# A change to a kernel

A Trainium2 kernel in Tile. Each change is traced through the code before it is run; then its result is given, and at the end why.

## The inputs

From the reference program:

~~~python
kernel_name = 'mk_xattn_ffn_d2_seqx_r4_8e1316'
~~~

The reference program's inputs, by name, type and shape:

~~~text
x: float32 [16, 112, 256]
ctx_1024: float32 [16, 375, 256]
mask_1x1xSxS2_ff0: float32 [1, 1, 112, 375]
mask_BxS_bk1: bool [16, 112]
L0_xattn_wq: float32 [256, 256]
L0_xattn_wk: float32 [256, 256]
L0_xattn_wv: float32 [256, 256]
L0_xattn_wo: float32 [256, 256]
L0_ffn_wr: float32 [8, 256]
L0_ffn_w1: float32 [8, 256, 1024]
L0_ffn_b1: float32 [8, 1024]
L0_ffn_w2: float32 [8, 1024, 256]
L0_ffn_b2: float32 [8, 256]
L1_ffn_gate_w: float32 [256, 8]
L1_ffn_w1: float32 [8, 256, 1024]
L1_ffn_w2: float32 [8, 1024, 256]
L1_ffn_w3: float32 [8, 256, 1024]
~~~

## The kernel

This version passes the check below. Parts that the changes do not touch are left out, as marked.

~~~python
from contextlib import ExitStack
import concourse.bass as bass
import concourse.tile as tile
from concourse import mybir
from concourse.masks import make_identity
from concourse._compat import with_exitstack
F32 = mybir.dt.float32
I32 = mybir.dt.int32
U32 = mybir.dt.uint32
U8 = mybir.dt.uint8
AF = mybir.ActivationFunctionType
ALU = mybir.AluOpType
AX = mybir.AxisListType
PSUM = bass.MemoryType.PSUM
DRAM = bass.MemoryType.DRAM
B, S, S2, D = 16, 112, 375, 256
H, HD = 16, 16
E, F = 8, 1024
KC = D // 128
FC = F // 128
NK, KT = 3, 125
T = B * S
TOP_K = 2
CAP = max(8, int(max(1, T * TOP_K // E) * 1.25))
NJ = CAP // S
ROWS = E * CAP
FULL = T
# ... lines 28 to 34 stand in the diff
JITTER2 = 0.02
assert CAP == NJ * S and S2 == NK * KT and CAP1 == 5 * ST and (FULL - CAP1) % (3 * ST) == 0
@with_exitstack
def xattn_ffn_kernel(ctx: ExitStack, tc: tile.TileContext, a: dict, out: bass.AP):
    nc = tc.nc
    const = ctx.enter_context(tc.tile_pool(name="const", bufs=1))
    dram = ctx.enter_context(tc.tile_pool(name="dram", bufs=1, space=DRAM))
    wpool = ctx.enter_context(tc.tile_pool(name="wpool", bufs=2))
    small = ctx.enter_context(tc.tile_pool(name="small", bufs=2))
    ident = const.tile([128, 128], F32, name="ident")
    make_identity(nc, ident)
    ones = const.tile([S, S], F32, name="ones")
    nc.gpsimd.memset(ones, 1.0)
    before = const.tile([S, S], F32, name="before")
    nc.gpsimd.affine_select(
        out=before, in_=ones, pattern=[[1, S]], compare_op=ALU.is_gt, fill=0.0, base=0, channel_multiplier=-1
    )
    iota8 = const.tile([S, E], F32, name="iota8")
# ... lines 53 to 66 stand in the diff
    bias1 = const.tile([S, B], F32, name="bias1")
    wrT = const.tile([128, KC, E], F32, name="wrT")
    gw = const.tile([128, KC, E], F32, name="gw")
    b1T = const.tile([128, E, FC], F32, name="b1T")
    mults = const.tile([S, B, TOP_K], F32, name="mults")
    dest1 = const.tile([S, B, TOP_K], I32, name="dest1")
    macc1 = const.tile([S, B + 1, E], F32, name="macc1")
    nc.gpsimd.memset(macc1[:, 0, :], 0.0)
    most = const.tile([1, 1], I32, name="most")
    def w_in(src, e, name, pool=wpool):
        t = pool.tile([128, KC, F], F32, tag="w", name=f"{name}_{e}")
        nc.sync.dma_start(out=t, in_=src[e].rearrange("(k p) f -> p k f", p=128))
        return t
    def w_out(src, e, name, pool=wpool):
# ... lines 81 to 86 stand in the diff
        nc.vector.bn_aggr(out=mv[:, j, :], in_=st)
    def rstd_of(mv, n):
        v = small.tile([S, n], F32, tag=f"var{n}", name="var")
        nc.vector.tensor_scalar(v, mv[:, :, 1], EPS, None, ALU.add)
        r = small.tile([S, n], F32, tag=f"rstd{n}", name="rstd")
        nc.vector.tensor_scalar(r.bitcast(I32), v.bitcast(I32), 1, None, ALU.arith_shift_right)
        nc.vector.tensor_scalar(r.bitcast(I32), r.bitcast(I32), -1.0, float(0x5F3759DF), ALU.mult, ALU.add)
        t = small.tile([S, n], F32, tag=f"newton{n}", name="newton")
        for _ in range(3):
            nc.gpsimd.tensor_tensor(t, r, r, ALU.mult)
            nc.gpsimd.tensor_tensor(t, t, v, ALU.mult)
            nc.gpsimd.tensor_scalar(t, t, -0.5, 1.5, ALU.mult, ALU.add)
# ... lines 99 to 106 stand in the diff
        for k in range(KC):
# ... lines 108 to 121 stand in the diff
            iota8.unsqueeze(1).unsqueeze(1).to_broadcast(full),
            num.unsqueeze(3).to_broadcast(full),
            ALU.is_equal,
# ... lines 125 to 131 stand in the diff
        return m
    def places(psum, tag, acc, t0, oh, m, n):
# ... lines 134 to 142 stand in the diff
    def scatter(name, slots, rows, src):
        inst = nc.gpsimd.indirect_dma_start(
            out=slots[:, :], out_offset=bass.IndirectOffsetOnAxis(ap=rows, axis=0), in_=src, in_offset=None
        ).ins
        if scattered[name]:
            tc.declare_no_dep(inst, group=name, reason="other rows")
# ... lines 149 to 159 stand in the diff
    c_T = [cpool.tile([128, KC, S2], F32, name=f"cT_{b}") for b in range(B)]
    with tc.tile_pool(name="aw", bufs=1) as aw, tc.tile_pool(name="ap", bufs=2) as ap, tc.tile_pool(
        name="ps_sc", bufs=4, space=PSUM
    ) as ps_sc, tc.tile_pool(name="ps_t", bufs=3, space=PSUM) as ps_t, tc.tile_pool(
        name="ps_av", bufs=1, space=PSUM
    ) as ps_av:
        wq = aw.tile([128, KC, D], F32, name="wq")
        wk = aw.tile([128, KC, D], F32, name="wk")
        wv = aw.tile([128, KC, D], F32, name="wv")
        wo = aw.tile([128, KC, D], F32, name="wo")
# ... lines 170 to 176 stand in the diff
            nc.sync.dma_start(out=c_nat[b], in_=a["ctx_1024"][b].rearrange("(c p) d -> p c d", p=KT))
        def load_x(b0, n):
            nc.sync.dma_start(out=x[:, b0 : b0 + n, :], in_=a["x"][b0 : b0 + n].rearrange("b s d -> s b d"))
        def load_w(q, t, n):
            q.dma_start(out=t, in_=a[f"L0_xattn_{n}"].rearrange("(k p) f -> p k f", p=128))
        load_c(0)
        load_w(nc.scalar, wk, "wk")
        load_x(0, 2)
        load_w(nc.scalar, wq, "wq")
        load_w(nc.sync, wv, "wv")
        nc.sync.dma_start(out=nmask, in_=a["mask_1x1xSxS2_ff0"][0, 0])
# ... lines 188 to 197 left out
        load_c(3)
        nc.sync.dma_start(out=wr_nat, in_=a["L0_ffn_wr"])
        nc.sync.dma_start(out=gw, in_=a["L1_ffn_gate_w"].rearrange("(k p) e -> p k e", p=128))
        nc.sync.dma_start(out=b1_nat, in_=a["L0_ffn_b1"].rearrange("e (k p) -> (e k) p", p=128))
        load_c(4)
        nc.sync.dma_start(out=mrow, in_=a["mask_BxS_bk1"])
        load_c(5)
        load_x(8, 4)
        for b in range(6, B):
            load_c(b)
# ... lines 208 to 223 stand in the diff
        band = ap.tile([128, 2, 4, HD], F32, tag="raw", name="band", bufs=1)
        nc.vector.tensor_copy(band, ident.rearrange("q (i p d) -> q p i d", i=4, p=2))
# ... lines 226 to 232 stand in the diff
            return ps_t.tile([128, 512], F32, tag="t", name=name)
        def context_T(b):
            for k in range(KC):
                ps = bank("ps_c")
                for c in range(NK):
                    nc.tensor.transpose(
                        ps[:, c * KT : (c + 1) * KT], c_nat[b][:, c, k * 128 : (k + 1) * 128], ident[:KT, :KT]
                    )
                if k:
                    nc.vector.tensor_copy(c_T[b][:, k, :], ps[:, :S2])
                else:
                    nc.scalar.copy(c_T[b][:, k, :], ps[:, :S2])
        def key_T(b, c):
            if c == 0:
                kTs[b] = ap.tile([128, KC, S2], F32, tag="kT", name="kT")
            ps = bank("ps_k")
            for k in range(KC):
                nc.tensor.matmul(
                    ps[:, :S2], wk[:, k, c * 128 : (c + 1) * 128], c_T[b][:, k, :], start=(k == 0), stop=(k == KC - 1)
                )
            nc.scalar.copy(kTs[b][:, c, :], ps[:, :S2])
# ... lines 254 to 268 left out
        def layer_norm1(g):
            mv = small.tile([S, QB, 2], F32, tag="mv1", name="mv1")
# ... lines 271 to 273 left out
        def normed1(g):
            mv, rstd = xn1[g]
# ... lines 276 to 285 left out
        def query_T(g):
            xnT = qTs[g]
            qT = qTs[g] = ap.tile([128, 2, KC, QB * S], F32, tag="qT", name="qT")
# ... lines 289 to 297 left out
            nc.vector.tensor_scalar(qT[:, 1], src, par[:, 1:2], None, ALU.mult)
        def queries_first(b):
            raw = raws.pop(b)
            ps = bank("ps_r")
            for n in range(NG):
                nc.tensor.transpose(ps[:S, n * 128 : (n + 1) * 128], raw[:, n, :], ident)
            src = ps[:S, :].rearrange("s (n i w) -> s n i w", n=NG, i=4)
            rs = small.tile([S, NG, 4, 1], F32, tag="rs", name="rs")
            nc.vector.reciprocal(rs, src[:, :, :, HD : HD + 1])
            o = ap.tile([S, NG, 4, HD], F32, tag="o", name="o", bufs=1)
            nc.vector.tensor_tensor(o, src[:, :, :, 0:HD], rs.to_broadcast([S, NG, 4, HD]), ALU.mult)
            raws[b] = o
        def heads_first(b):
            o = raws.pop(b).rearrange("s n i d -> s (n i d)")
            oTs[b] = ap.tile([128, KC, S], F32, tag="oT", name="oT", bufs=1)
            ps = bank("ps_u")
            for k in range(KC):
                nc.tensor.transpose(ps[:, k * S : (k + 1) * S], o[:, k * 128 : (k + 1) * 128], ident[:S, :S])
            nc.scalar.copy(oTs[b], ps[:, : KC * S].rearrange("p (k s) -> p k s", k=KC))
        def output(b):
            oT = oTs.pop(b)
            ps = bank("ps_o")
# ... lines 320 to 325 stand in the diff
        def normed2(b):
            mv, rstd = xn2[b]
            xn2[b] = normed(ap, mv, rstd, 0, x[:, b, :], "xn2", 6)
        def routing_T(b):
            xTs[b] = ap.tile([128, KC, S], F32, tag="xT", name="xT", bufs=1)
            ps = bank("ps_xT")
            for k in range(KC):
                nc.tensor.transpose(ps[:, k * S : (k + 1) * S], xn2[b][:, k * 128 : (k + 1) * 128], ident[:S, :S])
            nc.scalar.copy(xTs[b], ps[:, : KC * S].rearrange("p (k s) -> p k s", k=KC))
        def logits(b):
# ... lines 336 to 342 stand in the diff
                nc.tensor.matmul(ps[:S, :E], xT[:, k, :], wrT[:, k, :], start=(k == 0), stop=(k == KC - 1))
            nc.vector.tensor_copy(lgs[g][:, b - t0, :], ps[:S, :E])
# ... lines 345 to 371 stand in the diff
            qT, kT = qTs[b // QB], kTs[b]
            q0 = (b % QB) * S
            ps = []
            for i in range(4):
                r = slice(32 * i, 32 * i + 32)
                t = ps_sc.tile([S, S2], F32, tag="sc", name="ps_s")
                nc.tensor.matmul(t, qT[r, p, c, q0 : q0 + S], kT[r, c, :], start=True, stop=True)
                ps.append(t)
            return ps, small.tile([S, 4], F32, tag="nmx", name="nmx"), []
        def least(got, i):
            ps, nmx, ss = got
            s = ap.tile([S, S2], F32, tag="s", name="s", bufs=8)
            nc.vector.tensor_tensor_reduce(
                out=s, in0=ps[i], in1=nmask, scale=1.0, scalar=BIG, op0=ALU.add, op1=ALU.min,
                accum_out=nmx[:, i : i + 1],
            )
            ss.append(s)
        def exps(got, i):
            nc.scalar.activation(got[2][i], got[2][i], AF.Exp, bias=got[1][:, i : i + 1], scale=-1.0)
        def turn(k, got, c):
            pt = bank("ps_at")
            for i, s in enumerate(got[2]):
                nc.tensor.transpose(pt[:KT, i * S : (i + 1) * S], s[:, c * KT : (c + 1) * KT], ident[:S, :S])
            aT = ap.tile([KT, 4, S], F32, tag="aT", name="aT", bufs=4)
            src = pt[:KT, : 4 * S].rearrange("k (i s) -> k i s", i=4)
            if c == 1:
                nc.vector.tensor_copy(aT, src)
            else:
                nc.scalar.copy(aT, src)
            turned[k, c] = aT
        def weigh(k, c):
            b, n = divmod(k, NG)
            aT = turned.pop((k, c))
            if b not in avs:
                avs[b] = ps_av.tile([128, NG, S], F32, tag="av", name="av")
            for i in range(4):
                h = 8 * (n // 2) + 2 * i + n % 2
                nc.tensor.matmul(
                    avs[b][32 * i : 32 * i + 32, n, :],
                    vs[b % 2][:, c, h, :],
                    aT[:, i, :],
                    start=(c == 0),
                    stop=(c == NK - 1),
                )
            if n == NG - 1 and c == NK - 1:
                raws[b] = ap.tile([128, NG, S], F32, tag="raw", name="raw", bufs=1)
                nc.scalar.copy(raws[b], avs.pop(b))
        def small_T():
            mrow_f = ap.tile([B, S], F32, tag="raw", name="mrow_f", bufs=1)
# ... lines 421 to 427 stand in the diff
            nc.vector.tensor_copy(wrT, psr[:, : KC * E].rearrange("p (k e) -> p k e", e=E))
            psb = bank("psb")
            nc.tensor.transpose(psb[:, : E * FC], b1_nat, ident[: E * FC, : E * FC])
            nc.vector.tensor_copy(b1T, psb[:, : E * FC].rearrange("p (e k) -> p e k", k=FC))
        STEPS = NG * B
        beside = {}
        def put(step, place, f, *args):
            beside.setdefault((step, place), []).append((f, args))
        for b in range(B):
            if b:
                at = NG * (b - 1)
                put(at, 0, context_T, b)
                put(at + 1, 0, key_T, b, 0)
                put(at + 1, 2, value, b, 2, 1)
                put(at + 2, 0, key_T, b, 1)
                if b % QB == 0:
                    put(at - 3, 2, layer_norm1, b // QB)
                    put(at - 1, 0, normed1, b // QB)
                    put(at, 2, query_n, b // QB)
                    put(at + 3, 0, query_T, b // QB)
                put(at + 3, 1, value, b, 0, 2)
            at = NG * b
# ... lines 450 to 455 left out
        for g, (t0, n) in enumerate(GROUPS):
            at = NG * (t0 + n - 1) + 12
# ... lines 458 to 460 left out
        engines = {mybir.EngineType.PE, mybir.EngineType.Activation, mybir.EngineType.DVE}
        with tc.manual_schedule(engines=engines):
# ... lines 463 to 473 left out
            for step in range(max(at for at, _ in beside) + 1):
# ... lines 475 to 487 left out
                if now:
                    exps(got, 1)
                    least(got, 2)
                    least(got, 3)
                back = 2 <= step < STEPS + 2
                if back:
                    weigh(step - 2, 0)
                    weigh(step - 2, 1)
                if was:
                    turn(step - 1, was, 1)
                if now:
                    exps(got, 2)
                place(1)
                if now:
                    exps(got, 3)
                if back:
                    weigh(step - 2, 2)
                if was:
                    turn(step - 1, was, 2)
                place(2)
    HALVES = ((0, 3), (3, 2))
    with tc.tile_pool(name="fp", bufs=2) as fp, tc.tile_pool(name="fw", bufs=2) as fw, tc.tile_pool(name="ps_ft", bufs=2, space=PSUM) as ps_ft, tc.tile_pool(
# ... lines 510 to 516 stand in the diff
            after_scatters("xg", load)
# ... lines 518 to 523 stand in the diff
            for f in range(FC):
                ps = ps_fh.tile([128, 3 * S], F32, tag="h", name="ps_h")
                for k in range(KC):
                    nc.tensor.matmul(
                        ps[:, : nj * S],
                        w1[:, k, f * 128 : (f + 1) * 128],
                        xsT[:, k, j0 * S : (j0 + nj) * S],
                        start=(k == 0),
                        stop=(k == KC - 1),
                    )
                nc.scalar.activation(
# ... lines 535 to 551 stand in the diff
            (xs, b2), w1, w2 = nxt, w1_next, w2_next
            if e + 1 < E:
                nxt = load_slots(e + 1)
# ... lines 555 to 673 stand in the diff
    ) as vpool, tc.tile_pool(name="gw", bufs=2) as gwp, tc.tile_pool(name="ps_gh", bufs=2, space=PSUM) as ps_gh, tc.tile_pool(
        name="ps_gy", bufs=2, space=PSUM
    ) as ps_gy, tc.tile_pool(name="ps_gt", bufs=2, space=PSUM) as ps_gt:
        MAXT = 3
        def slots1(e, r0, nt):
            xs = gp.tile([ST, CAP1 // ST, D], F32, tag="xs", name="xs")
            row = e * FULL + r0
            load = nc.sync.dma_start(
                out=xs[:, :nt, :], in_=xg1[row : row + nt * ST, :].rearrange("(j p) d -> p j d", p=ST)
            )
            after_scatters("xg1", load)
            xT = gp.tile([128, KC, CAP1], F32, tag="xT", name="xT")
            for j in range(nt):
                ps = ps_gt.tile([128, KC, ST], F32, tag="t", name="ps_t")
                for k in range(KC):
                    nc.tensor.transpose(ps[:, k, :], xs[:, j, k * 128 : (k + 1) * 128], ident)
                nc.vector.tensor_copy(xT[:, :, j * ST : (j + 1) * ST], ps)
            return xT
        def hidden1(w1, w3, xT, j0, nt):
            n = nt * ST
            hT = gp.tile([128, FC, MAXT * ST], F32, tag="hT", name="hT")
            for f in range(FC):
# ... lines 696 to 726 left out
        pending = None
        xT = slots1(0, 0, CAP1 // ST)
        for e in range(E):
            w1, w3, w2 = weights1(e)
            xT_next = None
            for j0, nt in ((0, 3), (3, 2)):
                hT = hidden1(w1, w3, xT, j0, nt)
# ... lines 734 to 737 left out
                pending = (hT, w2, e * FULL + j0 * ST, nt)
            xT = xT_next
        result1(*pending)
        n_most = nc.values_load(most[0:1, 0:1], min_val=0, max_val=T)
        with tc.If(n_most > CAP1):
            for e in range(E):
                w1, w3, w2 = weights1(e)
                for r0 in range(CAP1, FULL, MAXT * ST):
                    hT = hidden1(w1, w3, slots1(e, r0, MAXT), 0, MAXT)
                    result1(hT, w2, e * FULL + r0, MAXT)
        for t in range(B):
            for k in range(TOP_K):
                yt = gp.tile([S, D], F32, tag="yt", name="yt", bufs=8)
                nc.gpsimd.indirect_dma_start(
                    out=yt,
                    out_offset=None,
                    in_=yg1[:, :],
                    in_offset=bass.IndirectOffsetOnAxis(ap=dest1[:, t, k : k + 1], axis=0),
# ... lines 756 to 781 left out
~~~

## The check

Each version is built for the chip and then run in the instruction-level simulator with its race detector on. The run must end, and the outputs must be finite and agree with the reference within bounds. A version can fail by a data race, a semaphore race, a deadlock, NaN or inf, wrong values, a read of memory that it has not written, or a refusal by the build. The simulator fills memory that was never written with NaN and refuses most reads of bytes that still belong to an earlier tile. Tile gives a tile its slot at its first write; tiles of one tag take their slots in the order in which the code first writes them, while other ready work may be reordered; a deadlock over slots is found when the kernel is built.

## Change 1, to the kernel above

~~~diff
--- before.py
+++ after.py
@@ -28,7 +28,8 @@
 CAP1 = 640
 ST = 128
 NG = 4
-G = 4
+GROUPS = ((0, 4), (4, 4), (8, 4), (12, 2), (14, 1), (15, 1))
+W = D + 4
 EPS = 1e-5
 NEG_BIG = 1.0e9
 BIG = 3.0e38
@@ -53,14 +54,18 @@
     nc.gpsimd.iota(iota8, pattern=[[1, E]], base=0, channel_multiplier=0, allow_small_or_imprecise_dtypes=True)
     spare = const.tile([S, 1], F32, name="spare")
     nc.gpsimd.iota(spare, pattern=[[0, 1]], base=ROWS, channel_multiplier=1, allow_small_or_imprecise_dtypes=True)
-    zeros = const.tile([128, D], F32, name="zeros")
-    nc.gpsimd.memset(zeros, 0.0)
-    xg = dram.tile([ROWS + S, D], F32, name="xg")
-    yg = dram.tile([ROWS + S, D], F32, name="yg")
+    blank = const.tile([128, W], F32, name="blank")
+    nc.gpsimd.memset(blank, 0.0)
+    nc.gpsimd.iota(
+        blank[:, W - 1 : W], pattern=[[0, 1]], base=T, channel_multiplier=1, allow_small_or_imprecise_dtypes=True
+    )
+    numbers = const.tile([S, B], F32, name="numbers")
+    nc.gpsimd.iota(numbers, pattern=[[S, B]], base=0, channel_multiplier=1, allow_small_or_imprecise_dtypes=True)
+    xg = dram.tile([ROWS + S, W], F32, name="xg")
+    xd = dram.tile([T + 128, D], F32, name="xd")
     xg1 = dram.tile([E * FULL, D], F32, name="xg1")
     yg1 = dram.tile([E * FULL, D], F32, name="yg1")
     x = const.tile([S, B, D], F32, name="x")
-    gates = const.tile([S, B, TOP_K], F32, name="gates")
     dest = const.tile([S, B, TOP_K], I32, name="dest")
     macc = const.tile([S, B + 1, E], F32, name="macc")
     nc.gpsimd.memset(macc[:, 0, :], 0.0)
@@ -81,6 +86,8 @@
         t = pool.tile([128, FC, D], F32, tag="w", name=f"{name}_{e}")
         nc.sync.dma_start(out=t, in_=src[e].rearrange("(k p) d -> p k d", p=128))
         return t
+    def of_group(n, shape, name, dtype=F32):
+        return small.tile([S, 4, *shape], dtype, tag=name, name=name)[:, :n]
     def stats(mv, j, xt):
         st = small.tile([S, 6], F32, tag="st", name="st")
         nc.vector.bn_stats(out=st, in_=xt)
@@ -99,8 +106,8 @@
             nc.gpsimd.tensor_tensor(r, r, t, ALU.mult)
         return r
     def normed(pool, mv, rstd, j, xt, tag, bufs=2):
-        xn = pool.tile([S, D], F32, tag=tag, name=tag, bufs=bufs)
-        nc.vector.tensor_scalar(xn, xt, mv[:, j, 0:1], rstd[:, j : j + 1], ALU.subtract, ALU.mult)
+        xn = pool.tile([S, W], F32, tag=tag, name=tag, bufs=bufs)
+        nc.vector.tensor_scalar(xn[:, :D], xt, mv[:, j, 0:1], rstd[:, j : j + 1], ALU.subtract, ALU.mult)
         return xn
     def transposed(psum, tag, dst, src):
         ps = psum.tile([128, KC, S], F32, tag=tag, name="ps_t")
@@ -108,14 +115,14 @@
             nc.tensor.transpose(ps[:, k, :], src[:, k * 128 : (k + 1) * 128], ident[:S, :S])
         nc.scalar.copy(dst, ps)
     def top2(lg, n):
-        srt = small.tile([S, n, 8], F32, tag=f"srt{n}", name="srt")
-        ind = small.tile([S, n, 8], U32, tag=f"ind{n}", name="ind")
+        srt = of_group(n, [8], "srt")
+        ind = of_group(n, [8], "ind", U32)
         for j in range(n):
             nc.vector.max(srt[:, j, :], lg[:, j, :])
             nc.vector.max_index(ind[:, j, :], srt[:, j, :], lg[:, j, :])
-        num = small.tile([S, n, TOP_K], F32, tag=f"num{n}", name="num")
+        num = of_group(n, [TOP_K], "num")
         nc.vector.tensor_copy(num, ind[:, :, 0:TOP_K])
-        oh = small.tile([S, n, TOP_K, E], F32, tag=f"oh{n}", name="oh")
+        oh = of_group(n, [TOP_K, E], "oh")
         full = [S, n, TOP_K, E]
         nc.vector.tensor_tensor(
             oh,
@@ -125,7 +132,7 @@
         )
         return srt, num, oh
     def choices(acc, t0, oh, n):
-        m = small.tile([S, n, E], F32, tag=f"m{n}", name="m")
+        m = of_group(n, [E], "m")
         nc.vector.tensor_tensor(m, oh[:, :, 0, :], oh[:, :, 1, :], ALU.add)
         for j in range(n):
             nc.vector.tensor_tensor(acc[:, t0 + j + 1, :], acc[:, t0 + j, :], m[:, j, :], ALU.add)
@@ -134,9 +141,9 @@
         psp = psum.tile([S, n, E], F32, tag=tag, name="ps_p")
         nc.tensor.matmul(psp, before, m, start=True, stop=False)
         nc.tensor.matmul(psp, ones, acc[:, t0 : t0 + n, :], start=False, stop=True)
-        pr = small.tile([S, n, TOP_K, E], F32, tag=f"pr{n}", name="pr")
+        pr = of_group(n, [TOP_K, E], "pr")
         nc.vector.tensor_tensor(pr, oh, psp.unsqueeze(2).to_broadcast([S, n, TOP_K, E]), ALU.mult)
-        pos = small.tile([S, n, TOP_K], F32, tag=f"pos{n}", name="pos")
+        pos = of_group(n, [TOP_K], "pos")
         nc.vector.tensor_reduce(pos, pr, AX.X, ALU.add)
         return pos
     scattered = {"xg": [], "xg1": []}
@@ -149,11 +156,24 @@
         tc.add_to_no_dep_group(name, inst)
         scattered[name].append(inst)
     def after_scatters(name, load):
-        for inst in scattered[name]:
+        wait_for(load.ins, scattered[name])
+    def wait_for(inst, others):
+        for other in others:
             tc.add_manual_dep(
-                load.ins, inst.name,
-                mybir.DependencyInfo(mybir.DependencyClass.Sync, mybir.DependencyReason.DATA), reason="slots",
+                inst, other.name,
+                mybir.DependencyInfo(mybir.DependencyClass.Sync, mybir.DependencyReason.DATA), reason="order",
             )
+    def add_to_tokens(name, e, total, token, y, added):
+        inst = nc.gpsimd.indirect_dma_start(
+            out=total[:, :], out_offset=bass.IndirectOffsetOnAxis(ap=token, axis=0), in_=y, in_offset=None,
+            compute_op=ALU.add,
+        ).ins
+        group = f"{name}{e}"
+        if added[-1]:
+            tc.declare_no_dep(inst, group=group, reason="other rows")
+        tc.add_to_no_dep_group(group, inst)
+        wait_for(inst, added[-2])
+        added[-1].append(inst)
     cstack = ExitStack()
     cpool = cstack.enter_context(tc.tile_pool(name="cpool", bufs=1))
     c_nat = [cpool.tile([KT, NK, D], F32, name=f"c_{b}") for b in range(B)]
@@ -170,7 +190,7 @@
         nmask = aw.tile([S, S2], F32, name="nmask")
         mrow = aw.tile([B, S], U8, name="mrow")
         wr_nat = ap.tile([E, D], F32, tag="xn2", name="wr_nat", bufs=6)
-        b1_nat = aw.tile([E * FC, 128], F32, name="b1_nat")
+        b1_nat = ap.tile([E * FC, 128], F32, tag="xT", name="b1_nat", bufs=1)
         vs = [aw.tile([KT, NK, H, 2 * HD], F32, name=f"v_{i}") for i in range(2)]
         par = aw.tile([128, 2], F32, name="par")
         def load_c(b):
@@ -208,16 +228,16 @@
             if b == 9:
                 load_x(12, 4)
         nc.sync.dma_start(
-            out=xg[0:ROWS, :].rearrange("(p r) d -> p r d", p=128),
-            in_=zeros.unsqueeze(1).to_broadcast([128, ROWS // 128, D]),
+            out=xg[0:ROWS, :].rearrange("(r p) d -> p r d", p=128),
+            in_=blank.unsqueeze(1).to_broadcast([128, ROWS // 128, W]),
         )
-        nc.sync.dma_start(out=yg[ROWS : ROWS + S, :], in_=zeros[:S, :])
+        based = [nc.sync.dma_start(out=xd[T : T + 128, :], in_=blank[:, :D]).ins]
         w1_next, w2_next = w_in(a["L0_ffn_w1"], 0, "w1"), w_out(a["L0_ffn_w2"], 0, "w2")
         for slots in (xg1, yg1):
             for e in range(E):
                 nc.sync.dma_start(
                     out=slots[e * FULL : (e + 1) * FULL, :].rearrange("(p r) d -> p r d", p=128),
-                    in_=zeros.unsqueeze(1).to_broadcast([128, FULL // 128, D]),
+                    in_=blank[:, :D].unsqueeze(1).to_broadcast([128, FULL // 128, D]),
                 )
         for v in vs:
             nc.gpsimd.memset(v, 1.0)
@@ -226,7 +246,6 @@
         nc.vector.tensor_reduce(par, band.rearrange("q p i d -> q p (i d)"), AX.X, ALU.add)
         nc.vector.tensor_scalar(par, par, -1.0 / HD**0.5, None, ALU.mult)
         QB = 2
-        GROUPS = ((0, 4), (4, 4), (8, 4), (12, 2), (14, 1), (15, 1))
         group_of = {b: g for g, (t0, n) in enumerate(GROUPS) for b in range(t0, t0 + n)}
         qTs, kTs, avs, raws, oTs, xTs, xn1, xn2, lgs, routed, turned = ({} for _ in range(11))
         def bank(name):
@@ -320,6 +339,7 @@
             for k in range(KC):
                 nc.tensor.matmul(ps[:S, :D], oT[:, k, :], wo[:, k, :], start=(k == 0), stop=(k == KC - 1))
             nc.vector.tensor_tensor(x[:, b, :], ps[:S, :D], x[:, b, :], ALU.add)
+            based.append(nc.sync.dma_start(out=xd[b * S : (b + 1) * S, :], in_=x[:, b, :]).ins)
             mv = small.tile([S, 1, 2], F32, tag="mv2", name="mv2")
             stats(mv, 0, x[:, b, :])
             xn2[b] = mv, rstd_of(mv, 1)
@@ -336,7 +356,7 @@
             g = group_of[b]
             t0, n = GROUPS[g]
             if b == t0:
-                lgs[g] = small.tile([S, n, E], F32, tag=f"lg{n}", name="lg")
+                lgs[g] = of_group(n, [E], "lg")
             xT = xTs.pop(b)
             ps = bank("ps_l")
             for k in range(KC):
@@ -345,27 +365,34 @@
         def route_a(g):
             t0, n = GROUPS[g]
             srt, num, oh = top2(lgs.pop(g), n)
-            routed[g] = srt, num, oh, choices(macc, t0, oh, n)
+            e2 = of_group(n, [], "e2")
+            nc.vector.tensor_tensor(e2, srt[:, :, 1], srt[:, :, 0], ALU.subtract)
+            nc.scalar.activation(e2, e2, AF.Exp)
+            m = choices(macc, t0, oh, n)
+            info = of_group(n, [W - D], "info")
+            den = of_group(n, [], "den")
+            nc.vector.tensor_scalar(den, e2, 1.0, None, ALU.add)
+            nc.vector.reciprocal(den, den)
+            nc.vector.tensor_tensor(info[:, :, 0], e2, den, ALU.mult)
+            nc.vector.tensor_tensor(info[:, :, 1], den, info[:, :, 0], ALU.subtract)
+            nc.vector.tensor_copy(info[:, :, 2], num[:, :, 0])
+            nc.vector.tensor_copy(info[:, :, 3], numbers[:, t0 : t0 + n])
+            for j in range(n):
+                nc.scalar.copy(xn2[t0 + j][:, D:W], info[:, j, :])
+            routed[g] = num, oh, m
         def route_b(g):
             t0, n = GROUPS[g]
-            srt, num, oh, m = routed.pop(g)
+            num, oh, m = routed.pop(g)
             pos = places(ps_t, "t", macc, t0, oh, m, n)
-            keep = small.tile([S, n, TOP_K], F32, tag=f"keep{n}", name="keep")
+            keep = of_group(n, [TOP_K], "keep")
             nc.vector.tensor_scalar(keep, pos, float(CAP), None, ALU.is_lt)
-            row = small.tile([S, n, TOP_K], F32, tag=f"row{n}", name="row")
+            row = of_group(n, [TOP_K], "row")
             nc.vector.scalar_tensor_tensor(row, num, float(CAP), pos, ALU.mult, ALU.add)
             nc.vector.scalar_tensor_tensor(row, row, spare, keep, ALU.subtract, ALU.mult)
             nc.vector.tensor_scalar(dest[:, t0 : t0 + n, :], row, spare, None, ALU.add)
             for j in range(n):
                 for k in range(TOP_K):
                     scatter("xg", xg, dest[:, t0 + j, k : k + 1], xn2[t0 + j])
-            e2 = small.tile([S, n], F32, tag=f"e2{n}", name="e2")
-            nc.vector.tensor_tensor(e2, srt[:, :, 1], srt[:, :, 0], ALU.subtract)
-            nc.scalar.activation(e2, e2, AF.Exp)
-            den = small.tile([S, n], F32, tag=f"den{n}", name="den")
-            nc.vector.tensor_scalar(den, e2, 1.0, None, ALU.add)
-            nc.vector.reciprocal(gates[:, t0 : t0 + n, 0], den)
-            nc.vector.tensor_tensor(gates[:, t0 : t0 + n, 1], e2, gates[:, t0 : t0 + n, 0], ALU.mult)
         def scores(k):
             b, n = divmod(k, NG)
             c, p = n // 2, n % 2
@@ -421,7 +448,7 @@
             nc.vector.tensor_copy(mrow_f, mrow)
             psm = bank("psm")
             nc.tensor.transpose(psm[:S, :B], mrow_f, ident[:B, :B])
-            nc.vector.tensor_scalar(bias1, psm[:S, :B], NEG_BIG, -NEG_BIG, ALU.mult, ALU.add)
+            nc.vector.tensor_scalar(bias1, psm[:S, :B], -NEG_BIG, NEG_BIG, ALU.mult, ALU.add)
             psr = bank("psr")
             for k in range(KC):
                 nc.tensor.transpose(psr[:, k * E : (k + 1) * E], wr_nat[:, k * 128 : (k + 1) * 128], ident[:E, :E])
@@ -510,7 +537,7 @@
         name="ps_fh", bufs=3, space=PSUM
     ) as ps_fh, tc.tile_pool(name="ps_fy", bufs=2, space=PSUM) as ps_fy:
         def load_slots(e):
-            t = fp.tile([S, NJ, D], F32, tag="xs", name="xs")
+            t = fp.tile([S, NJ, W], F32, tag="xs", name="xs")
             load = nc.sync.dma_start(
                 out=t, in_=xg[e * CAP : (e + 1) * CAP, :].rearrange("(j p) d -> p j d", p=S)
             )
@@ -518,6 +545,13 @@
             b2 = fp.tile([S, D], F32, tag="b2", name="b2")
             nc.sync.dma_start(out=b2, in_=a["L0_ffn_b2"][e : e + 1, :].to_broadcast([S, D]))
             return t, b2
+        def weights_of(xs, e):
+            gate = fp.tile([S, NJ], F32, tag="gate", name="gate", bufs=3)
+            nc.vector.scalar_tensor_tensor(gate, xs[:, :, D + 2], float(e), xs[:, :, D + 1], ALU.is_equal, ALU.mult)
+            nc.vector.tensor_tensor(gate, gate, xs[:, :, D], ALU.add)
+            token = fp.tile([S, NJ], I32, tag="token", name="token", bufs=3)
+            nc.vector.tensor_copy(token, xs[:, :, D + 3])
+            return gate, token
         def hidden0(xsT, w1, e, half):
             j0, nj = HALVES[half]
             hT = fp.tile([128, FC, 3 * S], F32, tag="hT", name="hT")
@@ -535,17 +569,21 @@
                     hT[:, f, : nj * S], ps[:, : nj * S], AF.Gelu_apprx_tanh, bias=b1T[:, e, f : f + 1]
                 )
             return hT
-        def result0(hT, w2, b2, y, half):
+        added = [based]
+        def result0(e, hT, w2, b2, half, gate, token):
             j0, nj = HALVES[half]
+            if half == 0:
+                added.append([])
             for j in range(nj):
                 ps = ps_fy.tile([S, D], F32, tag="y", name="ps_y")
                 for f in range(FC):
                     nc.tensor.matmul(
                         ps, hT[:, f, j * S : (j + 1) * S], w2[:, f, :], start=(f == 0), stop=(f == FC - 1)
                     )
-                nc.vector.tensor_tensor(y[:, j0 + j, :], ps, b2, ALU.add)
-        def store0(e, y):
-            nc.sync.dma_start(out=yg[e * CAP : (e + 1) * CAP, :].rearrange("(j p) d -> p j d", p=S), in_=y)
+                y = fp.tile([S, D], F32, tag="y", name="y", bufs=4)
+                nc.vector.tensor_tensor(y, ps, b2, ALU.add)
+                nc.vector.tensor_scalar(y, y, gate[:, j0 + j : j0 + j + 1], None, ALU.mult)
+                add_to_tokens("xd", e, xd, token[:, j0 + j : j0 + j + 1], y, added)
         nxt = load_slots(0)
         pending = None
         for e in range(E):
@@ -555,119 +593,187 @@
                 pool = wpool if e % 2 else fw
                 w1_next = w_in(a["L0_ffn_w1"], e + 1, "w1", pool)
                 w2_next = w_out(a["L0_ffn_w2"], e + 1, "w2", pool)
+            gate, token = weights_of(xs, e)
             xsT = fp.tile([128, KC, CAP], F32, tag="xsT", name="xsT")
             for j in range(NJ):
                 ps = ps_ft.tile([128, KC, S], F32, tag="t", name="ps_t")
                 for k in range(KC):
                     nc.tensor.transpose(ps[:, k, :], xs[:, j, k * 128 : (k + 1) * 128], ident[:S, :S])
                 nc.vector.tensor_copy(xsT[:, :, j * S : (j + 1) * S], ps)
-            y = fp.tile([S, NJ, D], F32, tag="y", name="y")
             for half in range(2):
                 hT = hidden0(xsT, w1, e, half)
                 if pending is not None:
-                    result0(*pending[0])
-                    if pending[1] is not None:
-                        store0(*pending[1])
-                pending = ((hT, w2, b2, y, half), (e, y) if half else None)
-        result0(*pending[0])
-        store0(*pending[1])
+                    result0(*pending)
+                pending = (e, hT, w2, b2, half, gate, token)
+        result0(*pending)
     with tc.tile_pool(name="bp", bufs=2) as bp, tc.tile_pool(name="ps_bs", bufs=2, space=PSUM) as ps_bs, tc.tile_pool(
         name="ps_bt", bufs=3, space=PSUM
     ) as ps_bt, tc.tile_pool(name="ps_bo", bufs=2, space=PSUM) as ps_bo, tc.tile_pool(
         name="ps_bl", bufs=1, space=PSUM
     ) as ps_bl:
-        def combine(t):
-            for k in range(TOP_K):
-                yt = bp.tile([S, D], F32, tag="yt", name="yt", bufs=6)
-                nc.gpsimd.indirect_dma_start(
-                    out=yt,
-                    out_offset=None,
-                    in_=yg[:, :],
-                    in_offset=bass.IndirectOffsetOnAxis(ap=dest[:, t, k : k + 1], axis=0),
-                )
-                nc.vector.scalar_tensor_tensor(
-                    x[:, t, :], yt, gates[:, t, k : k + 1], x[:, t, :], ALU.mult, ALU.add
-                )
-        def route1(g):
-            rstd = rstd_of(mv4s[g], G)
-            psl = ps_bl.tile([S, G, E], F32, tag="l", name="ps_l")
-            xns = []
-            for j in range(G):
-                b = g * G + j
-                xn = normed(bp, mv4s[g], rstd, j, x[:, b, :], "xn2", 6)
-                xns.append(xn)
-                xT = bp.tile([128, KC, S], F32, tag="xT", name="xT")
-                transposed(ps_bt, "t", xT, xn)
-                for k in range(KC):
-                    nc.tensor.matmul(
-                        psl[:, j, :], xT[:, k, :], gw[:, k, :], start=(k == 0), stop=(k == KC - 1)
-                    )
-            lg = small.tile([S, G, E], F32, tag="lg", name="lg")
-            nc.vector.tensor_copy(lg, psl)
-            srt, num, oh = top2(lg, G)
-            full = [S, G, TOP_K, E]
+        LOADS = ((0, 1), (1, 3), (4, 4), (8, 4), (12, 4))
+        for t0, n in LOADS:
+            load = nc.sync.dma_start(
+                out=x[:, t0 : t0 + n, :], in_=xd[t0 * S : (t0 + n) * S, :].rearrange("(b s) d -> s b d", s=S)
+            )
+            wait_for(load.ins, added[-1])
+        norm3, xn3, qTs, ss, aTs, pos_ = {}, {}, {}, {}, {}, {}
+        mv4s, norm4, xn4, xT4, lgs, routed = {}, {}, {}, {}, {}, {}
+        group_of = {b: g for g, (t0, n) in enumerate(GROUPS) for b in range(t0, t0 + n)}
+        def layer_norm3(i):
+            t0, n = LOADS[i]
+            mv = bp.tile([S, n, 2], F32, tag=f"mv3{n}", name="mv3")
+            for j in range(n):
+                stats(mv, j, x[:, t0 + j, :])
+            rstd = rstd_of(mv, n)
+            for j in range(n):
+                norm3[t0 + j] = mv, rstd, j
+        def normed3(b):
+            xn3[b] = normed(bp, *norm3.pop(b), x[:, b, :], "xn3", 3)
+        def query(b):
+            xn = xn3.pop(b)
+            ps = ps_bt.tile([128, 512], F32, tag="t", name="ps_q")
+            for k in range(KC):
+                nc.tensor.transpose(ps[:, k * S : (k + 1) * S], xn[:, k * 128 : (k + 1) * 128], ident[:S, :S])
+            qTs[b] = bp.tile([128, KC, S], F32, tag="qT", name="qT")
+            nc.scalar.activation(
+                qTs[b], ps[:, : KC * S].rearrange("p (k s) -> p k s", k=KC), AF.Copy, scale=-1.0 / D**0.5
+            )
+        def scores(b):
+            qT = qTs.pop(b)
+            ps = ps_bs.tile([S, S2], F32, tag="s", name="ps_s")
+            for k in range(KC):
+                nc.tensor.matmul(ps, qT[:, k, :], c_T[b][:, k, :], start=(k == 0), stop=(k == KC - 1))
+            s = bp.tile([S, S2], F32, tag="s", name="s", bufs=3)
+            nm = small.tile([S, 1], F32, tag="nm", name="nm", bufs=3)
+            nc.vector.tensor_tensor_reduce(
+                out=s, in0=ps, in1=bias1[:, b : b + 1].to_broadcast([S, S2]), scale=1.0, scalar=BIG,
+                op0=ALU.add, op1=ALU.min, accum_out=nm,
+            )
+            ss[b] = s, nm, small.tile([S, 1], F32, tag="sm", name="sm", bufs=4)
+        def exps(b):
+            s, nm, sm = ss[b]
+            nc.scalar.activation(s, s, AF.Exp, bias=nm, scale=-1.0, accum_out=sm)
+        def turn(b):
+            s, _, sm = ss.pop(b)
+            ps = ps_bt.tile([128, 512], F32, tag="t", name="ps_at")
+            for c in range(NK):
+                nc.tensor.transpose(ps[:KT, c * S : (c + 1) * S], s[:, c * KT : (c + 1) * KT], ident[:S, :S])
+            aT = bp.tile([KT, NK, S], F32, tag="aT", name="aT", bufs=3)
+            nc.scalar.copy(aT, ps[:KT, : NK * S].rearrange("k (c s) -> k c s", c=NK))
+            aTs[b] = aT, sm
+        def weigh(b):
+            aT, sm = aTs.pop(b)
+            po = ps_bo.tile([S, D], F32, tag="o", name="ps_o")
+            for c in range(NK):
+                nc.tensor.matmul(po, aT[:, c, :], c_nat[b][:, c, :], start=(c == 0), stop=(c == NK - 1))
+            pos_[b] = po, sm
+        def finish(b):
+            po, sm = pos_.pop(b)
+            rs = small.tile([S, 1], F32, tag="rs", name="rs")
+            nc.vector.reciprocal(rs, sm)
+            nc.vector.scalar_tensor_tensor(x[:, b, :], po, rs, x[:, b, :], ALU.mult, ALU.add)
+            g = group_of[b]
+            t0, n = GROUPS[g]
+            if b == t0:
+                mv4s[g] = bp.tile([S, n, 2], F32, tag=f"mv4{n}", name="mv4")
+            stats(mv4s[g], b - t0, x[:, b, :])
+            if b == t0 + n - 1:
+                norm4[g] = rstd_of(mv4s[g], n)
+        def normed4(b):
+            g = group_of[b]
+            xn4[b] = normed(bp, mv4s[g], norm4[g], b - GROUPS[g][0], x[:, b, :], "xn4", 9)
+        def routing_T(b):
+            ps = ps_bt.tile([128, 512], F32, tag="t", name="ps_xT")
+            for k in range(KC):
+                nc.tensor.transpose(ps[:, k * S : (k + 1) * S], xn4[b][:, k * 128 : (k + 1) * 128], ident[:S, :S])
+            xT4[b] = bp.tile([128, KC, S], F32, tag="xT", name="xT", bufs=3)
+            nc.scalar.copy(xT4[b], ps[:, : KC * S].rearrange("p (k s) -> p k s", k=KC))
+        def logits(b):
+            g = group_of[b]
+            t0, n = GROUPS[g]
+            if b == t0:
+                lgs[g] = of_group(n, [E], "lg")
+            xT = xT4.pop(b)
+            ps = ps_bl.tile([S, 4 * E], F32, tag="l", name="ps_l")
+            for k in range(KC):
+                nc.tensor.matmul(ps[:, :E], xT[:, k, :], gw[:, k, :], start=(k == 0), stop=(k == KC - 1))
+            nc.scalar.copy(lgs[g][:, b - t0, :], ps[:, :E])
+        def route_a(g):
+            t0, n = GROUPS[g]
+            lg = lgs.pop(g)
+            srt, num, oh = top2(lg, n)
+            routed[g] = lg, srt, num, oh, choices(macc1, t0, oh, n)
+        def route_b(g):
+            t0, n = GROUPS[g]
+            lg, srt, num, oh, m = routed[g]
+            pos = places(ps_bl, "l", macc1, t0, oh, m, n)
+            nc.vector.scalar_tensor_tensor(dest1[:, t0 : t0 + n, :], num, float(FULL), pos, ALU.mult, ALU.add)
+            for j in range(n):
+                for k in range(TOP_K):
+                    scatter("xg1", xg1, dest1[:, t0 + j, k : k + 1], xn4[t0 + j][:, :D])
+        def route_c(g):
+            t0, n = GROUPS[g]
+            lg, srt, num, oh, m = routed.pop(g)
+            full = [S, n, TOP_K, E]
             thr = srt[:, :, 0:TOP_K].unsqueeze(3).to_broadcast(full)
-            ab = small.tile([S, G, E], F32, tag="ab", name="ab")
+            ab = of_group(n, [E], "ab")
             nc.vector.scalar_tensor_tensor(ab, lg, -1.0, lg, ALU.mult, ALU.max)
-            f = small.tile(full, F32, tag="f", name="f")
+            f = of_group(n, [TOP_K, E], "f")
             nc.vector.tensor_tensor(f, ab.unsqueeze(2).to_broadcast(full), thr, ALU.max)
-            d = small.tile(full, F32, tag="d", name="d")
+            d = of_group(n, [TOP_K, E], "d")
             nc.vector.tensor_tensor(d, thr, lg.unsqueeze(2).to_broadcast(full), ALU.subtract)
-            keep = small.tile(full, F32, tag="keep1", name="keep")
+            keep = of_group(n, [TOP_K, E], "keep1")
             nc.vector.scalar_tensor_tensor(keep, f, JITTER2, d, ALU.mult, ALU.is_ge)
             nc.vector.tensor_tensor(keep[:, :, 1, :], keep[:, :, 1, :], oh[:, :, 0, :], ALU.is_gt)
             nc.vector.tensor_scalar(d, d, 0.0, None, ALU.max)
             nc.scalar.activation(d, d, AF.Exp, scale=-1.0)
             nc.vector.tensor_tensor(d, d, keep, ALU.mult)
-            t0 = g * G
-            mult = mults[:, t0 : t0 + G, :]
+            mult = mults[:, t0 : t0 + n, :]
             nc.vector.tensor_reduce(mult, d, AX.X, ALU.add)
             nc.vector.reciprocal(mult, mult)
-            pos = places(ps_bl, "l", macc1, t0, oh, choices(macc1, t0, oh, G), G)
-            nc.vector.scalar_tensor_tensor(dest1[:, t0 : t0 + G, :], num, float(FULL), pos, ALU.mult, ALU.add)
-            for j in range(G):
-                for k in range(TOP_K):
-                    scatter("xg1", xg1, dest1[:, t0 + j, k : k + 1], xns[j])
-        def attend(b, qT):
-            ps = ps_bs.tile([S, S2], F32, tag="s", name="ps_s")
-            for k in range(KC):
-                nc.tensor.matmul(ps, qT[:, k, :], c_T[b][:, k, :], start=(k == 0), stop=(k == KC - 1))
-            s = bp.tile([S, S2], F32, tag="s", name="s", bufs=3)
-            nc.vector.tensor_scalar(s, ps, 1.0 / D**0.5, bias1[:, b : b + 1], ALU.mult, ALU.add)
-            nm = small.tile([S, 1], F32, tag="nm", name="nm")
-            nc.vector.tensor_reduce(nm, s, AX.X, ALU.max, negate=True)
-            sm = small.tile([S, 1], F32, tag="sm", name="sm")
-            nc.scalar.activation(s, s, AF.Exp, bias=nm, accum_out=sm)
-            rs = small.tile([S, 1], F32, tag="rs", name="rs")
-            nc.vector.reciprocal(rs, sm)
-            pt = ps_bt.tile([KT, NK, S], F32, tag="t", name="ps_at")
-            for c in range(NK):
-                nc.tensor.transpose(pt[:, c, :], s[:, c * KT : (c + 1) * KT], ident[:S, :S])
-            aT = bp.tile([KT, NK, S], F32, tag="aT", name="aT")
-            nc.vector.tensor_copy(aT, pt)
-            po = ps_bo.tile([S, D], F32, tag="o", name="ps_o")
-            for c in range(NK):
-                nc.tensor.matmul(po, aT[:, c, :], c_nat[b][:, c, :], start=(c == 0), stop=(c == NK - 1))
-            nc.vector.scalar_tensor_tensor(x[:, b, :], po, rs, x[:, b, :], ALU.mult, ALU.add)
-        mv4s = {}
-        for g in range(B // G):
-            mv4s[g] = bp.tile([S, G, 2], F32, tag="mv4", name="mv4")
-            mv3 = small.tile([S, G, 2], F32, tag="mv", name="mv3")
-            for j in range(G):
-                combine(g * G + j)
-                stats(mv3, j, x[:, g * G + j, :])
-            rstd = rstd_of(mv3, G)
-            for j in range(G):
-                b = g * G + j
-                xn = normed(bp, mv3, rstd, j, x[:, b, :], "xn")
-                qT = bp.tile([128, KC, S], F32, tag="qT", name="qT")
-                transposed(ps_bt, "t", qT, xn)
-                attend(b, qT)
-                stats(mv4s[g], j, x[:, b, :])
-            route1(g)
-        pst = ps_bl.tile([S, G, E], F32, tag="l", name="ps_n")
-        nc.tensor.matmul(pst[:, 0, :], ones, macc1[:, B, :], start=True, stop=True)
-        nc.vector.tensor_reduce(most, pst[0:1, 0, :], AX.X, ALU.max)
+        beside = {}
+        def put(step, f, *args):
+            beside.setdefault(step, []).append((f, args))
+        for i, (t0, n) in enumerate(LOADS):
+            if t0 >= 4:
+                put(t0 - 4, layer_norm3, i)
+        for g, (t0, n) in enumerate(GROUPS):
+            at = t0 + n - 1 + (4 if n > 2 else 3)
+            for j in range(n):
+                put(at + j // 2, normed4, t0 + j)
+                put(at + 1 + j // 2, routing_T, t0 + j)
+                put(at + 2 + j // 2, logits, t0 + j)
+            at += 2 + (n - 1) // 2
+            put(at + 1, route_a, g)
+            put(at + 2, route_b, g)
+            put(at + 3, route_c, g)
+        engines = {mybir.EngineType.PE, mybir.EngineType.Activation, mybir.EngineType.DVE}
+        with tc.manual_schedule(engines=engines):
+            layer_norm3(0)
+            layer_norm3(1)
+            normed3(0)
+            query(0)
+            for step in range(max(beside) + 1):
+                if step < B:
+                    scores(step)
+                if step + 1 < B:
+                    normed3(step + 1)
+                if 1 <= step <= B:
+                    turn(step - 1)
+                if 2 <= step < B + 2:
+                    weigh(step - 2)
+                if step + 1 < B:
+                    query(step + 1)
+                if step < B:
+                    exps(step)
+                if 2 <= step < B + 2:
+                    finish(step - 2)
+                for f, args in beside.get(step, ()):
+                    f(*args)
+            pst = ps_bl.tile([S, 4 * E], F32, tag="l", name="ps_n")
+            nc.tensor.matmul(pst[:, :E], ones, macc1[:, B, :], start=True, stop=True)
+            nc.vector.tensor_reduce(most, pst[0:1, :E], AX.X, ALU.max)
     cstack.close()
     with tc.tile_pool(name="gp", bufs=2) as gp, tc.tile_pool(
         name="vpool", bufs=2
~~~

### Trace

1. The diff in order.
   - Constants: `G` goes, `GROUPS` moves up, `W = D + 4` = 260.
   - `blank` [128, W] and `numbers` [S, B] are new. `xg` widens, `yg` and `gates` go, and `xd` [1920, 256] in DRAM is new.
   - `of_group` makes tiles [S, 4, ...] in `small` with one tag per name. `normed` makes W columns.
   - `top2`, `choices` and `places` use `of_group`. `wait_for` and `add_to_tokens` are new.
   - `b1_nat` moves to tag "xT" (bufs=1). The slot fill becomes `(r p)`.
   - `output` stores x to `xd`. `route_a` writes `info`, and the sign of `bias1` flips.
   - The expert phase scatters with `compute_op=ALU.add` into `xd`.
   - The second attention phase becomes a stepped pipeline under `manual_schedule`, with tags lg, srt, num, oh, m, ab, f, d, keep1 and PSUM tags s, t, o, l.

2. Do the slot fill and token numbers fit? CAP = int(448 * 1.25) = 560, NJ = 5, ROWS = 4480 = 35 * 128. Row r*128+p gets token 1792+p. `xd` has 1920 rows, so the last is 1919, in bounds. `numbers` holds 112*b+p. The 112 rows of one block have distinct residues mod 128, so no index repeats within one DMA. This matters because the Trainium skill's DMA page says only one of two duplicate additions lands.

3. Can blank tokens repeat between blocks of one expert? An expert with more than 128 empty slots names one pad row in two DMAs, which `declare_no_dep` leaves unordered. Both add 0 * y = 0 into rows no load reads, so no value changes. Whether the race detector counts it depends on unseen counts. It stays a possible secondary fault.

4. Are the gates right? With e2 = exp(s1-s0) and den = 1/(1+e2), column 0 holds g1, column 1 holds g0-g1, and column 2 the first expert. `weights_of` computes (first==e)*(g0-g1)+g1, which gives g0 or g1. Blank rows give 0. `info` is copied into `xn2[...][:, D:W]` in `route_a`, before the scatters of `route_b`, so all 260 columns are written.

5. Are the additions ordered? At expert 0, `added` = [based, []], and `wait_for(inst, added[-2])` waits for the 16 stores and the pad fill. Expert 1 waits for the five additions of expert 0, and so on to expert 7. The x loads wait on `added[-1]`, the additions of expert 7, which follow the earlier ones by the chain. Real tokens occur once per expert. Ordering closes for the rows that are read.

6. Is the sign flip consistent? Queries are scaled by -1/16 and `bias1` is now +1e9 where masked. The sum is the negated score, `op1=ALU.min` gives its minimum nm, and exp(-s + nm) is the usual softmax. In `scores` only one DVE tensor input is PSUM. This closes.

7. `b1_nat` under "xT" with bufs=1 must be read by `small_T` before `routing_T(0)` takes the slot. The line placing `small_T` is left out; no finding.

8. Now the step table of the new pipeline. For n > 2, `at` = t0+n-1+4, otherwise +3.
   - g0 (0,4): at=7, logits 9,9,10,10, route_a/b/c at 11/12/13.
   - g1: logits 13,13,14,14, routes 15/16/17.
   - g2 (8,4): at=15, logits 17,17,18,18, then at=18, routes 19/20/21.
   - g3 (12,2): at=16, logits 18,18, at=18, routes 19/20/21.
   - g4 (14,1): at=17, logits 19, at=19, routes 20/21/22.
   - g5 (15,1): at=18, logits 20, at=20, routes 21/22/23.

   `finish(b)` runs at b+2: group 2 ends at 13 and group 3 at 15, before their `normed4`. Inputs are in time. `macc1` order also holds, since entries of a step are placed in g order.

9. Do two slots per `of_group` tag suffice? `small` is `bufs=2`, and `of_group` passes no bufs and drops the old n from the tags. Early groups: g0 releases its `srt` at 13 and g1 takes one at 15. At step 19 `route_a(2)` and `route_a(3)` first write `srt` for g2 and g3, taking both slots. Both remain needed, because `routed[g] = lg, srt, num, oh, ...` and `route_c` reads `thr = srt[:, :, 0:TOP_K]` at step 21.

10. Step 20 places, in g order, route_b(2), route_b(3), `route_a(4)`, then logits(15). `route_a(4)` calls `top2`, whose `nc.vector.max(srt[:, j, :], ...)` needs a third `srt` slot. The slot next in turn is g2's, whose last reader is `nc.vector.tensor_tensor(f, ..., thr, ALU.max)` and then the `d` subtraction in route_c(2), on DVE at step 21. `engines` includes DVE, so `manual_schedule` keeps that order: the write waits for an instruction behind it on the same queue.

11. Could an earlier release free it? No: neither `thr` nor `oh[:, :, 0, :]` is read for the last time before route_c. The tags `oh` and `num` have the same form (oh read in route_c, num in route_b).

12. `lg` meets it even sooner. g2's is written at 17, g3's at 18, and logits(14) at 19 needs the third through `nc.scalar.copy(lgs[g][:, b - t0, :], ps[:, :E])`. g2's `lg` is read by route_c(2) at 21. With that copy blocked on ACT, its PSUM tile "l" (`ps_bl` bufs=1) is not released, so `places` for g2 at 20 cannot take the bank. DVE then cannot pass route_b(2) to reach route_c(2). The cycle closes across ACT, PE and DVE.

13. Does the first phase hide the same trouble? There `route_a` and `route_b` keep only num, oh and m. Group bases `NG * (t0 + n - 1) + 12` are 64, 68 and 72 for the last three, but the offsets are left out. Nothing is concluded there.

14. Remaining places: `xn4` has 9 buffers. At step 18 g1's four were scattered at 16, while g2's four, g3's two and g4's and g5's one each make eight live. That fits. The PSUM tags sum to 2+3+2+1 = 8 banks, which fits exactly.

15. Weighing: the values and the order on `xd` hold on paper, and the pad-row overlap is only possible. The third live `lg` and `srt` against two slots depends on no data and occurs on every schedule that keeps the written order. A slot deadlock is found when the kernel is built, before any simulation. The forecast is a deadlock around steps 19 to 21 of the second attention phase.

Verdict before the run: it deadlocks (chance of passing: 8 in 100).

### Result

The version deadlocked.

~~~text
DeadlockException: Deadlock detected!
Tile v1_2_8938 (needed by I-8939, InstDMACopy from kernel.py::83) is waiting for a slot of tag 'w' of pool 'wpool' (bufs=2); all of that tag's slots are held by v1_0_8502, v3_0_8504.
Tile rstd_7474 (needed by I-7475, InstTensorScalarPtr from kernel.py::99) is waiting for a slot of tag 'rstd4' of pool 'small' (bufs=2); all of that tag's slots are held by rstd_7279, rstd_7425.
If the tiles on a line above must be live at the same time, raise bufs= for their tag or give some of them another tag.
  line 884, in kernel: with tile.TileContext(nc) as tc:
~~~

## Trying a fix

The `rstd4` line is the root; the `w` line, a later expert's weight load, likely only waits behind it. In the second attention phase `layer_norm3` takes `rstd4` tiles at steps 0 and 4 (7279, 7425), last read by `normed3(7)` at step 6 and `normed3(11)` at step 10. `finish(3)` at step 5 calls `rstd_of(mv4s[g], n)`: tile 7474, a third against two slots. Its DVE write stands before `normed3(7)` under `manual_schedule`. The stepped `finish` set this off. Both norm series need two slots each, so the later one moves to `bp`. Hidden behind it: `lg` has four live at step 20, `srt` and `oh` three, as steps 9 to 12 of the trace show; `xT`, with four in the written order at step 17, gets a fourth buffer too. Using `bp` leaves the crowded first phase's space unchanged.

~~~diff
--- before.py
+++ after.py
@@ -87,14 +87,14 @@
         nc.sync.dma_start(out=t, in_=src[e].rearrange("(k p) d -> p k d", p=128))
         return t
-    def of_group(n, shape, name, dtype=F32):
-        return small.tile([S, 4, *shape], dtype, tag=name, name=name)[:, :n]
+    def of_group(n, shape, name, dtype=F32, pool=small, bufs=2):
+        return pool.tile([S, 4, *shape], dtype, tag=name, name=name, bufs=bufs)[:, :n]
     def stats(mv, j, xt):
         st = small.tile([S, 6], F32, tag="st", name="st")
         nc.vector.bn_stats(out=st, in_=xt)
         nc.vector.bn_aggr(out=mv[:, j, :], in_=st)
-    def rstd_of(mv, n):
+    def rstd_of(mv, n, pool=small):
         v = small.tile([S, n], F32, tag=f"var{n}", name="var")
         nc.vector.tensor_scalar(v, mv[:, :, 1], EPS, None, ALU.add)
-        r = small.tile([S, n], F32, tag=f"rstd{n}", name="rstd")
+        r = pool.tile([S, n], F32, tag=f"rstd{n}", name="rstd")
         nc.vector.tensor_scalar(r.bitcast(I32), v.bitcast(I32), 1, None, ALU.arith_shift_right)
         nc.vector.tensor_scalar(r.bitcast(I32), r.bitcast(I32), -1.0, float(0x5F3759DF), ALU.mult, ALU.add)
@@ -115,6 +115,6 @@
             nc.tensor.transpose(ps[:, k, :], src[:, k * 128 : (k + 1) * 128], ident[:S, :S])
         nc.scalar.copy(dst, ps)
-    def top2(lg, n):
-        srt = of_group(n, [8], "srt")
+    def top2(lg, n, pool=small, bufs=2):
+        srt = of_group(n, [8], "srt", pool=pool, bufs=bufs)
         ind = of_group(n, [8], "ind", U32)
         for j in range(n):
@@ -123,5 +123,5 @@
         num = of_group(n, [TOP_K], "num")
         nc.vector.tensor_copy(num, ind[:, :, 0:TOP_K])
-        oh = of_group(n, [TOP_K, E], "oh")
+        oh = of_group(n, [TOP_K, E], "oh", pool=pool, bufs=bufs)
         full = [S, n, TOP_K, E]
         nc.vector.tensor_tensor(
@@ -680,5 +680,5 @@
             stats(mv4s[g], b - t0, x[:, b, :])
             if b == t0 + n - 1:
-                norm4[g] = rstd_of(mv4s[g], n)
+                norm4[g] = rstd_of(mv4s[g], n, bp)
         def normed4(b):
             g = group_of[b]
@@ -688,5 +688,5 @@
             for k in range(KC):
                 nc.tensor.transpose(ps[:, k * S : (k + 1) * S], xn4[b][:, k * 128 : (k + 1) * 128], ident[:S, :S])
-            xT4[b] = bp.tile([128, KC, S], F32, tag="xT", name="xT", bufs=3)
+            xT4[b] = bp.tile([128, KC, S], F32, tag="xT", name="xT", bufs=4)
             nc.scalar.copy(xT4[b], ps[:, : KC * S].rearrange("p (k s) -> p k s", k=KC))
         def logits(b):
@@ -694,5 +694,5 @@
             t0, n = GROUPS[g]
             if b == t0:
-                lgs[g] = of_group(n, [E], "lg")
+                lgs[g] = of_group(n, [E], "lg", pool=bp, bufs=4)
             xT = xT4.pop(b)
             ps = ps_bl.tile([S, 4 * E], F32, tag="l", name="ps_l")
@@ -703,5 +703,5 @@
             t0, n = GROUPS[g]
             lg = lgs.pop(g)
-            srt, num, oh = top2(lg, n)
+            srt, num, oh = top2(lg, n, bp, 3)
             routed[g] = lg, srt, num, oh, choices(macc1, t0, oh, n)
         def route_b(g):
~~~

Every tile of the stepped phase should now find a slot whose last reader stands earlier in the code: `rstd4` two per pool, `lg` four, `srt` and `oh` three, `xT` four. The additions lie in `bp`, about 2 KiB per partition, in a phase without the first phase's tiles. What remains is what the deadlock hid from the simulator: two additions of one expert may name the same pad row, and the race detector may object. Chance of passing: 74 in 100.

The patched version failed with a data race.

~~~text
RaceCondition: Single-core race (core 0)
READ(xd_85) without proper synchronization with prior op WRITE(xd_85) that updates DMASW0_49 to 96, but this READ only waited on DMASW0_49 >= 80. Both are SDMA packets (numbered per (queue, engine) ring, over the whole run, in the order their producers registered them): prior is packet #40 on SWDGE queue 0 (qPoolDynamic) engine 10; current is packet #41 on SWDGE queue 0 (qPoolDynamic) engine 13: different SDMA engines of one queue, and nothing but a waited semaphore orders packets across engines. Remedy: wait the earlier DMA's semaphore before issuing the later one, or keep every packet of one [cut]
[cut]
~~~

### A second try, on top of the first

The run shows the slot deadlock gone and the race that step 3 of the trace thought possible now showing. The message is cut at its end. An accumulating DMA reads `xd` while an earlier write is not waited for: packets #40 and #41, engines 10 and 13. After the 32 scatters into `xg`, these are the ninth and tenth additions, expert 1's blocks 3 and 4; the wait for 80 covers expert 0 only. `declare_no_dep` leaves one expert's blocks unordered. The fill with `blank` gives slot row r the token T + r mod 128, so slots 336 to 431 share pad rows with slots 464 to 559 when both are empty. The claim "other rows" is then false. The repair makes the 560 pad tokens of an expert distinct: 128 * j is added to pad tokens of block j, and `xd` grows by that.

~~~diff
--- before.py
+++ after.py
@@ -63,5 +63,5 @@
     nc.gpsimd.iota(numbers, pattern=[[S, B]], base=0, channel_multiplier=1, allow_small_or_imprecise_dtypes=True)
     xg = dram.tile([ROWS + S, W], F32, name="xg")
-    xd = dram.tile([T + 128, D], F32, name="xd")
+    xd = dram.tile([T + NJ * 128, D], F32, name="xd")
     xg1 = dram.tile([E * FULL, D], F32, name="xg1")
     yg1 = dram.tile([E * FULL, D], F32, name="yg1")
@@ -232,5 +232,10 @@
             in_=blank.unsqueeze(1).to_broadcast([128, ROWS // 128, W]),
         )
-        based = [nc.sync.dma_start(out=xd[T : T + 128, :], in_=blank[:, :D]).ins]
+        based = [
+            nc.sync.dma_start(
+                out=xd[T : T + NJ * 128, :].rearrange("(r p) d -> p r d", p=128),
+                in_=blank[:, :D].unsqueeze(1).to_broadcast([128, NJ, D]),
+            ).ins
+        ]
         w1_next, w2_next = w_in(a["L0_ffn_w1"], 0, "w1"), w_out(a["L0_ffn_w2"], 0, "w2")
         for slots in (xg1, yg1):
@@ -546,4 +551,6 @@
             nc.sync.dma_start(out=b2, in_=a["L0_ffn_b2"][e : e + 1, :].to_broadcast([S, D]))
             return t, b2
+        apart = fp.tile([S, NJ], F32, tag="apart", name="apart", bufs=1)
+        nc.gpsimd.iota(apart, pattern=[[128, NJ]], base=0, channel_multiplier=0, allow_small_or_imprecise_dtypes=True)
         def weights_of(xs, e):
             gate = fp.tile([S, NJ], F32, tag="gate", name="gate", bufs=3)
@@ -551,5 +558,8 @@
             nc.vector.tensor_tensor(gate, gate, xs[:, :, D], ALU.add)
             token = fp.tile([S, NJ], I32, tag="token", name="token", bufs=3)
-            nc.vector.tensor_copy(token, xs[:, :, D + 3])
+            place_f = fp.tile([S, NJ], F32, tag="place_f", name="place_f")
+            nc.vector.scalar_tensor_tensor(place_f, xs[:, :, D + 3], float(T), apart, ALU.is_ge, ALU.mult)
+            nc.vector.tensor_tensor(place_f, place_f, xs[:, :, D + 3], ALU.add)
+            nc.vector.tensor_copy(token, place_f)
             return gate, token
         def hidden0(xsT, w1, e, half):
~~~

Within a block the residues mod 128 differ, and blocks now stand 128 apart, so an expert's 560 indices are distinct. The largest is 1792 + 512 + 127 = 2431, inside the 2432 rows of `xd`, whose rows from T on are all zeroed before expert 0's additions. Real tokens stay below T and are unchanged. Experts still wait for one another. The expert phase gains two tiny tags. A later race, or wrong values in the second attention phase, could still show, since the simulation stopped before it. Chance of passing: 83 in 100.

The patched version passed the check.

The last run confirms that the patched version builds and passes; it was not run on a chip. It cures both the deadlock and the pad-row overlap. It costs more space in `bp`, `fp` and `xd`, a larger zero fill of `xd`, and a few small instructions for the pad tokens. The sentence "Both norm series need two slots each" is wrong for `rstd4`: the later series needs one at a time, because the `normed4` calls of the first two groups end at steps 8 and 12, before the next tile is asked for at steps 9 and 13. At most three `rstd4` tiles are live at once. No run tested `xT` `bufs=4` alone. "steps 9 to 12 of the trace show" covers a third `lg`, not the fourth. "about 2 KiB" is more than 2.5 KiB. The "crowded first phase" rested partly on left-out lines.

## Why change 1 failed

The rule for slots: `rstd_of` keeps its results in one tag per n of `small` (`bufs=2`) for all its callers, and `manual_schedule` fixes the order on DVE. A new tile first written on DVE needs a slot whose last reader, if it is on DVE too, stands earlier in that order.

The old code normalised a group's four blocks before it asked for the next `rstd4`, so two slots sufficed.

The rule for the second fault: `declare_no_dep` holds only while those DMAs of one group that nothing else orders name different rows. An accumulating DMA reads its rows before it writes them, and, as the message puts it, nothing but a waited semaphore orders packets across engines. Before the change, blank rows carried no token and no expert added into shared rows, because results went to the disjoint rows of `yg`.

On a chip. The build stops while the instructions are being ordered, so no program exists and nothing reaches a chip.

The trace in hindsight. The outcome was right but by another tag: the steps never counted `rstd4`. Steps 9 to 12 decided the forecast, and their counts hold: `lg` would run out at step 19 and `srt` at step 20. Step 11 is wrong about `num`: its last reads, in route_b(2) and route_b(3), come before `route_a(4)` within step 20, so only `oh` has the form of `srt`. The `lg` and `srt` shortage is real on the printed code but later, and no run showed it, since the first try widened these tags together with the `rstd4` cure. Step 14 counts `xn4` and the PSUM tags but leaves out `xT`, which has three buffers. Step 15 places the deadlock wrongly: "around steps 19 to 21"; the reported one is at step 5. Step 3's pad-row overlap was the second fault: the first try's run reported a race on `xd`, and the patched version, with distinct pad tokens, passed. Step 3 is also right that no value read later changes, so that race was one of order in rows that no load reads. Steps 7 and 13 rested on left-out lines; the patched version built and passed with the first phase's tags unchanged.

To carry over. When serial code becomes a stepped pipeline under `manual_schedule`, count live tiles for every tag a shared helper makes, `rstd_of` included, merging all its callers. Compare each new first write with the last read of the slot it needs. Where `declare_no_dep` claims other rows, check the padding rows too.
